# A change to a kernel

A Trainium2 kernel in raw Bass. Each change is traced through the code before it is run; then its result is given, and at the end why.

## The inputs

From the reference program:

~~~python
kernel_name = 'mk_xattn_ffn_d1_seqx_r4_5a5a89'
~~~

The reference program's inputs, by name, type and shape:

~~~text
x: float32 [4, 512, 256]
ctx_1024: float32 [4, 512, 256]
L0_xattn_Wq: float32 [256, 256]
L0_xattn_bq: float32 [256]
L0_xattn_Wk: float32 [256, 256]
L0_xattn_bk: float32 [256]
L0_xattn_Wv: float32 [256, 256]
L0_xattn_bv: float32 [256]
L0_xattn_Wo: float32 [256, 256]
L0_xattn_bo: float32 [256]
L0_ffn_w1: float32 [1024, 256]
L0_ffn_b1: float32 [1024]
L0_ffn_w2: float32 [256, 1024]
L0_ffn_b2: float32 [256]
~~~

## The kernel

This version passes the check below. Parts that the changes do not touch are left out, as marked.

~~~python
from contextlib import ExitStack
import concourse.bass as bass
from concourse import mybir
ALU = mybir.AluOpType
ACT = mybir.ActivationFunctionType
AX = mybir.AxisListType
F32 = mybir.dt.float32
F32R = mybir.dt.float32r
BF16 = mybir.dt.bfloat16
P = 128
B, S, D = 4, 512, 256
H, DH = 16, 16
F = 1024
REACH = 64
EPS = 1e-5
BIG = 3.0e38
C = D // P
TT = S // P
FC = F // P
QB = 32
NB = S // QB
WB = 2 * REACH // QB + 1
WIN = WB * QB
UNITS = 4
HU = H // UNITS
PER_BANK = 3
NWIN = UNITS * NB
STEPS = -(-NWIN // PER_BANK)
AHEAD = 3
RING = 6
TPAD = REACH // QB
TJ = NB + 2 * TPAD
SCALE = DH ** -0.5
C_IDENT, C_QUAD, C_HEAD, C_DELTA, C_EDGE = 0, 128, 256, 264, 296
C_END = C_EDGE + 2 * QB
def windows_of(t):
    return [(n // NB, n % NB, n - PER_BANK * t)
            for n in range(PER_BANK * t, min(PER_BANK * (t + 1), NWIN))]
def runs_of(t):
    out = []
    for u, j, slot in windows_of(t):
        if out and out[-1][0] == u:
            out[-1][2] += 1
        else:
            out.append([u, j, 1, slot])
    return out
def finished_blocks(t):
    out = []
    for u, j, n, _ in runs_of(t):
        before = max(0, j - TPAD)
        after = NB if j + n == NB else max(0, j + n - TPAD)
        if after > before:
            out.append((u, before, after))
    return out
def last_step(u):
    return (NB * (u + 1) - 1) // PER_BANK
class Banks:
    def __init__(self, names):
        self.place, self.uses = {}, [0] * 8
        for name, i in names:
            self.place[name] = (i, self.uses[i])
            self.uses[i] += 1
T1_AT = (9, 12)
FILL_AT = {STEPS: ("k", 0), STEPS + 1: ("q", 0), STEPS + 2: ("q", 1)}
HALF = S // 2
def bank_uses(prefetch, attention=True, weights=False):
    next_scores = [(("scores of next", t), t) for t in range(AHEAD)]
    if not attention:
        return Banks([(("k", 0), 3), (("k", 1), 4), (("norm1_t", 0), 5), (("norm1_t", 1), 0),
                      (("q", 0), 1), (("q", 1), 2), (("v", 0), 3), (("v", 1), 4)] + next_scores)
    names = []
    for t in range(STEPS + AHEAD + 1):
        if AHEAD <= t < STEPS:
            names.append((("scores", t), t % RING))
        for u in range(UNITS):
            if t - AHEAD - 1 == (NB * u) // PER_BANK:
                names.append((("context", u), 6 + u % 2))
        if prefetch and t in T1_AT:
            names.append((("norm1_t", T1_AT.index(t)), (t + 2) % RING))
        if prefetch and t in FILL_AT:
            names.append((FILL_AT[t], t % RING))
    names += [(("k", 1), 1), (("v", 0), 2)] * prefetch + [("alpha1", 3)] * weights
    names += [(("attn_out", i), (4, 5, 3, 0)[i]) for i in range(TT)]
    names += [(("v", 1), 1)] * prefetch + [("alpha2", 5)] * weights
    names += next_scores * prefetch
    names += [(("norm2_t", 0), 3), (("norm2_t", 1), 4)]
    names += [(("hidden", i), (5, 3, 4)[i % 3]) for i in range(FC)]
    return Banks(names + [(("ffn_out", i), 6 + i) for i in range(2)])
DVE_OWN = 60
def xattn_ffn_kernel(nc, x, ctx_t, wq_t, wk_t, wv_t, wo_t, w1_t, w2_t, cols, rows, consts, out):
    START, FIRST = bank_uses(True, attention=False), bank_uses(True, weights=True)
    LOOP, LAST = bank_uses(True), bank_uses(False)
    with ExitStack() as ctx:
        def sb(name, shape, dt=F32):
            return ctx.enter_context(nc.sbuf_tensor(name, shape, dt))
        def sem(name):
            return ctx.enter_context(nc.semaphore(name))
        bank = [ctx.enter_context(nc.psum_tensor(f"bank{i}", [P, 512], F32)) for i in range(8)]
        wq = sb("wq", [P, C, D])
        wk = sb("wk", [P, C, D])
        wv = sb("wv", [P, C, D])
        wo = sb("wo", [P, C, D])
# ... lines 103 to 111 left out
        alpha2 = sb("alpha2", [P, D])
        col = sb("col", [P, 3 * C + FC])
        bo_row = sb("bo_row", [P, D])
        b2_row = sb("b2_row", [P, D])
        const = sb("const", [P, C_END])
        quad_ones = sb("quad_ones", [P, P], F32R)
        ident16 = sb("ident16", [P, P], BF16)
        edge16 = sb("edge16", [P, 2, QB], BF16)
        ones = sb("ones", [P, P])
        minus_half = sb("minus_half", [P, TT])
        eps = sb("eps", [P, TT])
        wait_slot = sb("wait_slot", [P, 1])
        ident = const[:, C_IDENT:C_IDENT + P]
        head_mask = const[:, C_HEAD:C_HEAD + 2 * HU]
        delta = const[:, C_DELTA:C_DELTA + QB]
        bq, bk, bv, b1 = col[:, 0:C], col[:, C:2 * C], col[:, 2 * C:3 * C], col[:, 3 * C:]
        x_in = sb("x_in", [P, TT, D])
        ctx_in = sb("ctx_in", [P, C, S])
        x_bo = sb("x_bo", [P, TT, D])
        stats1 = sb("stats1", [P, TT, 6])
        mv1 = sb("mv1", [P, TT, 2])
        rstd1 = sb("rstd1", [P, TT])
        norm1 = sb("norm1", [P, TT, D])
        norm1_t = sb("norm1_t", [P, C, S])
        q_t = sb("q_t", [P, C, S + 2 * REACH])
        k_t = sb("k_t", [P, C, S])
        v_t = sb("v_t", [P, C, S])
        k_diag = sb("k_diag", [P, UNITS, NB, P])
        v_ones = sb("v_ones", [P, UNITS, NB, P])
        part_max = sb("part_max", [P, 2, TJ, WB])
        neg_max = sb("neg_max", [P, 2, NB])
        max_diag = sb("max_diag", [P, 2, S + 2 * REACH], F32R)
        probs = sb("probs", [P, 3, PER_BANK, WIN])
# ... lines 145 to 155 left out
        hid_lo = sb("hid_lo", [P, 3, S], F32R)
        const_loaded = sem("const_loaded")
        x_loaded = sem("x_loaded")
        ctx_loaded = sem("ctx_loaded")
        wq_loaded, wk_loaded, wv_loaded = sem("wq_loaded"), sem("wk_loaded"), sem("wv_loaded")
        wo_loaded, w12_loaded = sem("wo_loaded"), sem("w12_loaded")
        rows_loaded = sem("rows_loaded")
        y_free = sem("y_free")
        tables_ready = sem("tables_ready")
        zeros_ready = sem("zeros_ready")
        signs_ready = sem("signs_ready")
        abs_ready = sem("abs_ready")
        filled = [sem(f"filled{i}") for i in range(8)]
        emptied = [sem(f"emptied{i}") for i in range(8)]
        dve_done, pool_done = sem("dve_done"), sem("pool_done")
        stats1_ready, rstd1_ready, norm1_ready = sem("stats1_ready"), sem("rstd1_ready"), sem("norm1_ready")
        k_diag_dve, k_diag_pool, v_ready = sem("k_diag_dve"), sem("k_diag_pool"), sem("v_ready")
        x_bo_ready = sem("x_bo_ready")
        max_ready, shifted = sem("max_ready"), sem("shifted")
        half_read = sem("half_read")
        ctx_raw_ready, attn_ready = sem("ctx_raw_ready"), sem("attn_ready")
        x1_b2_ready = sem("x1_b2_ready")
        stats2_ready, rstd2_ready, norm2_ready = sem("stats2_ready"), sem("rstd2_ready"), sem("norm2_ready")
        n2_hi_ready = sem("n2_hi_ready")
        hid_hi_ready, hid_lo_ready = sem("hid_hi_ready"), sem("hid_lo_ready")
        y_ready = sem("y_ready")
        def part(tile_ap, offset, *dims):
            return bass.AP(tile_ap.tensor, tile_ap.offset + offset, [tile_ap.ap[0], *dims])
        def uses_before(plan, b, name):
            if name[0] == "scores" and name[1] < AHEAD:
                name = ("scores of next", name[1])
                if plan is FIRST:
                    plan = START
                else:
# ... lines 190 to 196 left out
        def of_last_row(plan, b, name):
            i, _ = LOOP.place[name]
            assert FIRST.place[name] == LOOP.place[name] and FIRST.uses[i] == LOOP.uses[i]
            return LOOP, b - 1, name
        def wait_filled(eng, plan, b, name):
            i, before = uses_before(plan, b, name)
            eng.wait_ge(filled[i], before + 1)
            return i
        def wait_read(eng, plan, b, name):
            i, before = uses_before(plan, b, name)
            eng.wait_ge(emptied[i], before + 1)
        class Own:
            def __init__(self, eng, done):
                self.eng, self.done, self.base, self.n = eng, done, 0, 0
            def mark(self, ins):
                self.n += 1
                return ins.then_inc(self.done, 1)
            def wait(self):
                self.eng.wait_ge(self.done, self.base + self.n)
            def enter(self, base):
                self.base, self.n = base, 0
        def tokens(dram, offset):
            return bass.AP(dram.tensor, offset, [[D, P], [P * D, TT], [1, D]])
        def features(dram, offset):
            return bass.AP(dram.tensor, offset, [[S, P], [P * S, C], [1, S]])
        block = ctx.enter_context(nc.Block())
        @block.sync
        def _(sp):
            def load_weights(tile, dram, loaded):
                sp.dma_start(tile, dram.rearrange("(c p) n -> p c n", p=P)).then_inc(loaded, 16)
            sp.dma_start(x_in[:, :, :], tokens(x, 0)).then_inc(x_loaded, 16)
            load_weights(wk[:, :, :], wk_t, wk_loaded)
            sp.dma_start(ctx_in[:, :, :], features(ctx_t, 0)).then_inc(ctx_loaded, 16)
            sp.dma_start(const[:, :], consts).then_inc(const_loaded, 16)
            sp.dma_start(col[:, :], cols).then_inc(const_loaded, 16)
            load_weights(wq[:, :, :], wq_t, wq_loaded)
            load_weights(wv[:, :, :], wv_t, wv_loaded)
            sp.dma_start(bo_row[:, :], rows[0:1, :].partition_broadcast(P)).then_inc(rows_loaded, 16)
            sp.dma_start(b2_row[:, :], rows[1:2, :].partition_broadcast(P)).then_inc(rows_loaded, 16)
            load_weights(w1, w1_t, w12_loaded)
            load_weights(w2, w2_t, w12_loaded)
            load_weights(wo[:, :, :], wo_t, wo_loaded)
            def load_row(next_row, rows_done, projected):
                sp.wait_ge(x_bo_ready, rows_done)
                sp.wait_ge(norm1_ready, rows_done)
                sp.wait_ge(v_ready, projected)
                sp.dma_start(x_in[:, :, :], tokens(x, next_row)).then_inc(x_loaded, 16)
                sp.dma_start(ctx_in[:, :, :], features(ctx_t, next_row)).then_inc(ctx_loaded, 16)
            load_row(S * D, 1, C)
            with sp.Fori(1, B - 1) as b:
                next_row = sp.snap(b * (S * D) + S * D)
                rows_done, projected = sp.snap(b + 1), sp.snap(C * b + C)
                load_row(next_row, rows_done, projected)
        @block.gpsimd
        def _(pool):
            own = Own(pool, pool_done)
            def rstd(stats_ready, made, ready, mv, dst, tiles):
                pool.wait_ge(stats_ready, made)
                own.mark(pool.tensor_tensor(dst[:, tiles], mv[:, tiles, 1], eps[:, tiles], ALU.add))
                own.wait()
                pool.tensor_tensor(dst[:, tiles], dst[:, tiles], minus_half[:, tiles],
                                   ALU.pow).then_inc(ready, 1)
            def add_row(dst, src, row, ready):
                pool.tensor_tensor(dst, src, part(row[:, :], 0, [0, TT], [1, D]), ALU.add).then_inc(ready, 1)
            def k_diag_odd(plan, b, m):
                wait_read(pool, plan, b, ("k", m))
                for p in range(HU):
                    dst = k_diag[:, 2 * m + 1, :, QB * p:QB * (p + 1)]
                    keys = k_t[:, m, :].rearrange("r (j k) -> r j k", k=QB)
                    mask = head_mask[:, 2 * p + 1:2 * p + 2]
                    if p == 0:
                        i = pool.tensor_tensor(dst, keys, part(mask, 0, [0, NB], [0, QB]), ALU.mult)
                    else:
                        i = pool.tensor_scalar(dst, keys, mask, 1.0, ALU.mult, ALU.mult)
                i.then_inc(k_diag_pool, 1)
            def add_bv(b, m, half):
                pool.wait_ge(ctx_raw_ready, 2 * C * b + (2 * m + half + 1))
                q = slice(HALF * half, HALF * (half + 1))
                pool.tensor_tensor(attn_t[:, m, q], num[:, m, q], part(bv[:, m:m + 1], 0, [0, HALF]),
                                   ALU.add).then_inc(attn_ready, 1)
            def iteration(plan, b):
                prefetch = plan is not LAST
                if prefetch:
                    rstd(stats1_ready, b + 2, rstd1_ready, mv1, rstd1, slice(0, TT))
                for m in range(C):
                    for half in range(2):
                        add_bv(b, m, half)
                for half in range(2):
                    rstd(stats2_ready, 2 * b + (half + 1), rstd2_ready, mv2, rstd2,
                         slice(TT // 2 * half, TT // 2 * (half + 1)))
                if prefetch:
                    k_diag_odd(plan, b, 0)
                wait_read(pool, plan, b, ("attn_out", TT - 1))
                if plan is FIRST:
                    wait_filled(pool, plan, b, "alpha2")
                add_row(x1_b2, x1[:, :, :], b2_row, x1_b2_ready)
                if prefetch:
                    k_diag_odd(plan, b, 1)
                    add_row(x_bo[:, :, :], x_in[:, :, :], bo_row, x_bo_ready)
            pool.memset(minus_half[:, :], -0.5)
            pool.memset(eps[:, :], EPS)
            pool.memset(ones[:, :], 1.0)
            pool.memset(v_ones[:, :, :, :], 0.0).then_inc(zeros_ready, 1)
            pool.wait_ge(zeros_ready, 1)
            rstd(stats1_ready, 1, rstd1_ready, mv1, rstd1, slice(0, TT))
            pool.wait_ge(const_loaded, 32)
            for m in range(C):
                k_diag_odd(START, 0, m)
            pool.wait_ge(rows_loaded, 32)
            add_row(x_bo[:, :, :], x_in[:, :, :], bo_row, x_bo_ready)
            iteration(FIRST, 0)
            before = own.n
            with pool.Fori(1, B - 1) as b:
                own.enter((b - 1) * 3 + before)
                iteration(LOOP, b)
# ... lines 312 to 315 left out
        def _(act):
            def copy_norm1_t(plan, b, c):
                i = wait_filled(act, plan, b, ("norm1_t", c))
                act.activation(norm1_t[:, c, :], bank[i][:, :], ACT.Identity).then_inc(emptied[i], 1)
            def project_bias(plan, b, kind, m):
                dst, bias = {"q": (q_dst, bq), "k": (k_dst, bk)}[kind]
                i = wait_filled(act, plan, b, (kind, m))
                act.activation(dst[m], bank[i][:, :], ACT.Identity, bias=bias[:, m:m + 1]).then_inc(emptied[i], 1)
            q_dst = [q_t[:, m, REACH:REACH + S] for m in range(C)]
            k_dst = [k_t[:, m, :] for m in range(C)]
            def exp_step(plan, b, t):
                act.wait_ge(shifted, b * STEPS + (t + 1))
                i, _ = uses_before(plan, b, ("scores", t))
                w = WIN * len(windows_of(t))
                act.activation(probs[:, t % 3, :, :].rearrange("p a b -> p (a b)")[:, 0:w],
                               bank[i][:, 0:w], ACT.Exp, scale=SCALE).then_inc(emptied[i], 1)
            def num_den(plan, b, u, half):
                m, r = u // 2, 64 * (u % 2)
                q = slice(HALF * half, HALF * (half + 1))
                i = wait_filled(act, plan, b, ("context", u))
                if u == 2:
                    act.wait_ge(ctx_raw_ready, 2 * C * b + (half + 1))
                act.activation(num[r:r + 64, m, q], bank[i][r:r + 64, q], ACT.Identity)
                act.activation(den[r:r + 64, q], bank[i][64 - r:128 - r, q],
                               ACT.Identity).then_inc(emptied[i] if half else half_read, 1)
            def size_of_weights(n):
                if n == 0:
                    act.wait_ge(signs_ready, 4)
                w = raw[:, C * F // 2 * n:C * F // 2 * (n + 1)]
                act.activation(w, w, ACT.Abs).then_inc(abs_ready, 1)
            def iteration(plan, b):
                prefetch = plan is not LAST
                for t in range(STEPS + 2):
                    if t < STEPS:
                        exp_step(plan, b, t)
                    if prefetch and t + AHEAD in FILL_AT:
                        project_bias(plan, b, *FILL_AT[t + AHEAD])
                    for u in range(UNITS):
                        if t == last_step(u) + 2:
                            num_den(plan, b, u, 0)
                            num_den(plan, b, u, 1)
                    if prefetch and t + AHEAD in T1_AT:
                        copy_norm1_t(plan, b, T1_AT.index(t + AHEAD))
                    if plan is FIRST and 12 <= t < 16:
                        size_of_weights(t - 12)
                    if plan is not FIRST and t == 6:
                        act.wait_ge(y_ready, b)
                        act.dma_start(tokens(out, (b - 1) * (S * D)), y[:, :, :]).then_inc(y_free, 16)
                if prefetch:
                    project_bias(plan, b, "k", 1)
                for c in range(C):
                    i = wait_filled(act, plan, b, ("norm2_t", c))
                    act.activation(n2_hi[:, c, :], bank[i][:, :], ACT.Identity).then_inc(n2_hi_ready, 1)
                if plan is FIRST:
                    wait_read(act, plan, b, "alpha1")
                for i in range(FC):
                    k = wait_filled(act, plan, b, ("hidden", i))
                    act.activation(hid[:, i % 3, :], bank[k][:, :], ACT.Gelu, bias=b1[:, i:i + 1],
                                   scale=alpha1[:, i:i + 1]).then_inc(emptied[k], 1)
                    wait_read(act, plan, b, ("hidden", i))
                    act.activation(hid_hi[:, i % 3, :], hid[:, i % 3, :],
                                   ACT.Identity).then_inc(hid_hi_ready, 1)
            act.wait_ge(const_loaded, 32)
            for m in range(C):
                project_bias(START, 0, "k", m)
            for c in range(C):
                copy_norm1_t(START, 0, c)
            act.wait_ge(tables_ready, 1)
            for m in range(C):
                project_bias(START, 0, "q", m)
            act.sem_inc(y_free, 16)
            iteration(FIRST, 0)
            with act.Fori(1, B - 1) as b:
                iteration(LOOP, b)
            iteration(LAST, B - 1)
            act.wait_ge(y_ready, B)
            act.dma_start(tokens(out, (B - 1) * S * D), y[:, :, :]).then_inc(y_free, 16)
            act.wait_ge(y_free, 16 * B + 16)
        @block.vector
        def _(dve):
            own = Own(dve, dve_done)
            def statistics(src, stats, mv, stats_ready, tiles):
                for t in tiles:
                    own.mark(dve.bn_stats(stats[:, t, :], src[:, t, :]))
                own.wait()
                dve.memset(wait_slot[:, :], 0.0)
                for t in tiles:
                    i = dve.bn_aggr(mv[:, t, :], stats[:, t, :])
                i.then_inc(stats_ready, 1)
            def normalize(src, mv, rstd, dst, rstd_ready, made, ready, tiles):
                dve.wait_ge(rstd_ready, made)
                for t in tiles:
                    i = dve.tensor_scalar(dst[:, t, :], src[:, t, :], mv[:, t, 0:1], rstd[:, t:t + 1],
                                          ALU.subtract, ALU.mult)
                i.then_inc(ready, 1)
            def k_diag_even(plan, b, m, heads):
                wait_read(dve, plan, b, ("k", m))
                for p in heads:
                    i = dve.tensor_scalar(
                        k_diag[:, 2 * m, :, QB * p:QB * (p + 1)],
                        k_t[:, m, :].rearrange("r (j k) -> r j k", k=QB),
                        head_mask[:, 2 * p:2 * p + 1], None, ALU.mult)
                if HU - 1 in heads:
                    i.then_inc(k_diag_dve, 1)
            def v_transpose(plan, b, m):
                i = wait_filled(dve, plan, b, ("v", m))
                dve.transpose(v_t[:, m, :], bank[i][:, :]).then_inc(emptied[i], 1)
            def v_place(plan, b, m, heads):
                wait_read(dve, plan, b, ("v", m))
                for p in heads:
                    r = slice(QB * p, QB * (p + 1))
                    dst = v_ones[r, 2 * m, 0, DH * p:DH * (p + 1)]
                    i = dve.tensor_copy(
                        part(dst, 0, [NB * P + 64, 2], [P, NB], [1, DH]),
                        v_t[r, m, :].rearrange("k (j s d) -> k s j d", j=NB, s=2))
                if HU - 1 in heads:
                    i.then_inc(v_ready, 1)
            def step_max(plan, b, t, rows_on=0):
                i = wait_filled(dve, plan, b, (("scores", "scores of next")[rows_on], t))
                for u, j, n, slot in runs_of(t):
                    own.mark(dve.tensor_reduce(
                        part_max[:, u % 2, j + TPAD:j + TPAD + n, :].rearrange("p a b -> p (a b)"),
                        bank[i][:, WIN * slot:WIN * (slot + n)].rearrange("p (a b) -> p a b", b=QB),
                        AX.X, ALU.max, apply_transpose=True))
                own.wait()
                for u, i0, i1 in finished_blocks(t):
                    first = part_max[:, u % 2, i0, WB - 1:WB]
                    last = own.mark(dve.tensor_reduce(
                        neg_max[:, u % 2, i0:i1],
                        part(first, 0, [WB, i1 - i0], [WB - 1, WB]),
                        AX.X, ALU.max, negate=True))
                own.wait()
                for u, i0, i1 in finished_blocks(t):
                    n = i1 - i0
                    last = dve.tensor_tensor(
                        max_diag[:, u % 2, REACH + QB * i0:REACH + QB * i1].rearrange("p (a b) -> p a b", b=QB),
                        part(delta, 0, [0, n], [1, QB]),
                        part(neg_max[:, u % 2, i0:i1], 0, [1, n], [0, QB]), ALU.mult)
                last.then_inc(max_ready, 1)
            def reciprocal(q):
                own.mark(dve.reciprocal(den[:, q], den[:, q]))
            def divide(m, half):
                own.wait()
                q = slice(HALF * half, HALF * (half + 1))
                dve.tensor_tensor(num[:, m, q], num[:, m, q], den[:, q], ALU.mult).then_inc(ctx_raw_ready, 1)
            def wait_num_den(plan, b, m, half):
                if half:
                    wait_read(dve, plan, b, ("context", 2 * m))
                    wait_read(dve, plan, b, ("context", 2 * m + 1))
                else:
                    dve.wait_ge(half_read, UNITS * b + (2 * m + 2))
            def sign_of_weights(n):
                if n == 0:
                    dve.wait_ge(w12_loaded, 32)
                neg = x1[:, :, :].rearrange("p t d -> p (t d)")
                w = raw[:, TT * D * n:TT * D * (n + 1)]
                sign = (sign1, sign2)[n // 2][:, :, :].rearrange("p a b -> p (a b)")
                if n:
                    dve.wait_ge(signs_ready, n)
                own.mark(dve.tensor_scalar(neg, w, 0.0, None, ALU.is_lt))
                own.wait()
                dve.scalar_tensor_tensor(out=sign[:, TT * D * (n % 2):TT * D * (n % 2 + 1)], in0=w, scalar=0.0,
                                         in1=neg, op0=ALU.is_gt, op1=ALU.subtract).then_inc(signs_ready, 1)
            def mean_size(plan, name, dst, count):
                i = wait_filled(dve, plan, 0, name)
                dve.tensor_scalar(dst[:, :], bank[i][:, 0:dst.shape[1]], 1.0 / count, None,
                                  ALU.mult).then_inc(emptied[i], 1)
            def residual(plan, b, i):
                k = wait_filled(dve, plan, b, ("attn_out", i))
                dve.tensor_tensor(x1[:, i, :], bank[k][:, 0:D], x_bo[:, i, :], ALU.add).then_inc(emptied[k], 1)
            def statistics2(plan, b, half):
                tiles = range(TT // 2 * half, TT // 2 * (half + 1))
                for i in tiles:
                    wait_read(dve, plan, b, ("attn_out", i))
                statistics(x1, stats2, mv2, stats2_ready, tiles)
            def scale_out(plan, b, i):
                k = wait_filled(dve, *of_last_row(plan, b, ("ffn_out", i)))
                dve.tensor_tensor(norm2[:, 2 * i:2 * i + 2, :], bank[k][:, :].rearrange("p (t d) -> p t d", d=D),
                                  part(alpha2[:, :], 0, [0, 2], [1, D]), ALU.mult).then_inc(emptied[k], 1)
            def finish_row(plan, b):
                for i in range(2):
                    wait_read(dve, *of_last_row(plan, b, ("ffn_out", i)))
                dve.wait_ge(x1_b2_ready, b)
                dve.wait_ge(y_free, 16 * b)
                dve.tensor_tensor(y[:, :, :], norm2[:, :, :], x1_b2[:, :, :], ALU.add).then_inc(y_ready, 1)
            def iteration(plan, b):
                prefetch = plan is not LAST
                recip_at = (last_step(1) + AHEAD + 3, last_step(1) + AHEAD + 5)
                if plan is not FIRST:
                    for i in range(2):
                        scale_out(plan, b, i)
                for t in range(AHEAD, STEPS):
                    step_max(plan, b, t)
                    if plan is not FIRST and t == 4:
                        finish_row(plan, b)
                    if prefetch and t == 5:
                        dve.wait_ge(x_loaded, 16 * b + 32)
                        statistics(x_in, stats1, mv1, stats1_ready, range(TT))
                    if prefetch and t == 7:
                        normalize(x_in, mv1, rstd1, norm1, rstd1_ready, b + 2, norm1_ready, range(TT))
                    if plan is FIRST and 8 <= t < 12:
                        sign_of_weights(t - 8)
                    for half in range(2):
                        for piece in range(2):
                            if t == recip_at[half] + piece:
                                if piece == 0:
                                    wait_num_den(plan, b, 0, half)
                                q0 = HALF * half + HALF // 2 * piece
                                reciprocal(slice(q0, q0 + HALF // 2))
                                if piece == 1:
                                    divide(0, half)
                if prefetch:
                    k_diag_even(plan, b, 0, range(HU))
                for half in range(2):
                    wait_num_den(plan, b, 1, half)
# ... lines 531 to 554 left out
                for i in range(FC):
                    if prefetch:
# ... lines 557 to 559 left out
                        elif i < 5:
                            v_place(plan, b, 0, heads)
                        elif i == 5:
                            k_diag_even(plan, b, 1, range(HU))
                        else:
                            v_place(plan, b, 1, heads)
                    dve.wait_ge(hid_hi_ready, b * FC + (i + 1))
                    dve.tensor_tensor(hid_lo[:, i % 3, :], hid[:, i % 3, :], hid_hi[:, i % 3, :].bitcast(F32),
# ... lines 568 to 571 left out
            dve.memset(q_t[:, :, REACH + S:], 0.0)
            dve.wait_ge(x_loaded, 16)
            statistics(x_in, stats1, mv1, stats1_ready, range(TT))
            dve.wait_ge(const_loaded, 32)
            dve.tensor_copy(quad_ones[:, :], const[:, C_QUAD:C_QUAD + P])
            dve.tensor_copy(ident16[:, :], ident)
            dve.tensor_copy(edge16[:, :, :].rearrange("p a b -> p (a b)"),
                            const[:, C_EDGE:C_END]).then_inc(tables_ready, 1)
            normalize(x_in, mv1, rstd1, norm1, rstd1_ready, 1, norm1_ready, range(TT))
            for m in range(C):
                k_diag_even(START, 0, m, range(HU))
            dve.wait_ge(zeros_ready, 1)
            for m in range(C):
                for u in (2 * m, 2 * m + 1):
                    dve.tensor_copy(part(v_ones[:, u, 0, 64 * (1 - u % 2):], 0, [P, NB], [DH, HU], [1, DH]),
                                    part(const[:, C_QUAD:], 0, [0, NB], [QB, HU], [0, DH]))
                v_transpose(START, 0, m)
                v_place(START, 0, m, range(HU))
            for t in range(AHEAD):
                step_max(START, -1, t, 1)
            iteration(FIRST, 0)
            before = own.n
            with dve.Fori(1, B - 1) as b:
                own.enter((b - 1) * DVE_OWN + before)
                iteration(LOOP, b)
                assert own.n == DVE_OWN, own.n
            own.enter((B - 2) * DVE_OWN + before)
            iteration(LAST, B - 1)
            for i in range(2):
# ... lines 601 to 603 left out
        def _(pe):
            def take(plan, b, name):
                i, before = uses_before(plan, b, name)
                if not (isinstance(before, int) and before == 0):
                    pe.wait_ge(emptied[i], before)
                return i
            def transpose_norm(plan, b, kind, src, c, tiles=range(TT)):
                i, _ = uses_before(plan, b, (kind, c))
                if 0 in tiles:
                    take(plan, b, (kind, c))
                for t in tiles:
                    ins = pe.transpose(bank[i][:, P * t:P * (t + 1)], src[:, t, P * c:P * (c + 1)], ident)
                if TT - 1 in tiles:
                    ins.then_inc(filled[i], 1)
            def project(plan, b, kind, m):
                w, src = {"q": (wq, norm1_t), "k": (wk, ctx_in), "v": (wv, ctx_in)}[kind]
                i = take(plan, b, (kind, m))
                for c in range(C):
                    ins = pe.matmul(bank[i][:, :], w[:, c, P * m:P * (m + 1)], src[:, c, :],
                                    start=(c == 0), stop=(c == C - 1))
                ins.then_inc(filled[i], 1)
            def scores(plan, b, t, rows_on=0):
                i = take(plan, b, (("scores", "scores of next")[rows_on], t))
                b = b + rows_on
                n = len(windows_of(t))
                pe.matmul(part(bank[i][:, 0:1], 0, [WIN, n], [WIN - QB, 2], [1, QB]), ident16[:, :],
                          part(edge16[:, 0, 0:1], 0, [0, n], [QB, 2], [1, QB]),
                          start=True, stop=False, skip_group_check=True)
                for u, j, slot in windows_of(t):
                    if j == 0 and u % 2 == 0:
                        pe.wait_ge(k_diag_dve, C * b + (u // 2 + 1))
                    if j == 0 and u % 2 == 1:
                        pe.wait_ge(k_diag_pool, C * b + (u // 2 + 1))
                    w0 = 1 if j < TPAD else 0
                    w1_ = WB - 1 if j >= NB - TPAD else WB
                    ins = pe.matmul(bank[i][:, WIN * slot + QB * w0:WIN * slot + QB * w1_],
                                    k_diag[:, u, j, :], q_t[:, u // 2, QB * (j + w0):QB * (j + w1_)],
                                    start=False, stop=False, skip_group_check=True)
                ins.then_inc(filled[i], 1)
            def shift(plan, b, t):
                i, _ = uses_before(plan, b, ("scores", t))
                u, j, _ = windows_of(t)[-1]
                last = NB * u + min(j + 2 * TPAD, NB - 1)
                pe.wait_ge(max_ready, b * STEPS + (last // PER_BANK + 1))
                for u, j, n, slot in runs_of(t):
                    ins = pe.matmul(bank[i][:, WIN * slot:WIN * (slot + n)], quad_ones[:, :],
                                    part(max_diag[:, u % 2, QB * j:QB * j + 1], 0, [QB, n], [1, WIN]),
                                    start=False, stop=True, skip_group_check=True)
                ins.then_inc(shifted, 1)
            def context(plan, b, t):
                wait_read(pe, plan, b, ("scores", t))
                for u, j, slot in windows_of(t):
                    if j == 0:
                        take(plan, b, ("context", u))
                        pe.wait_ge(v_ready, C * b + (u // 2 + 1))
                    i, _ = uses_before(plan, b, ("context", u))
                    i0, i1 = max(0, j - TPAD), min(NB, j + TPAD + 1)
                    w0 = i0 - j + TPAD
                    ins = pe.matmul(bank[i][:, QB * i0:QB * i1], v_ones[:, u, j, :],
                                    probs[:, t % 3, slot, QB * w0:QB * (w0 + i1 - i0)],
                                    start=(j == 0), stop=(j == NB - 1), skip_group_check=True)
                    if j == NB - 1:
                        ins.then_inc(filled[i], 1)
            def attention_out(plan, b, i):
                pe.wait_ge(attn_ready, 2 * C * b + (2 * C - 1 + i // (TT // 2)))
                k = take(plan, b, ("attn_out", i))
                for m in range(C):
                    ins = pe.matmul(bank[k][:, 0:D], attn_t[:, m, P * i:P * (i + 1)], wo[:, m, :],
                                    start=(m == 0), stop=(m == C - 1))
                ins.then_inc(filled[k], 1)
            def sums_of_sizes(plan, which):
                k = take(plan, 0, which)
                pe.wait_ge(abs_ready, 2 if which == "alpha1" else 4)
                for i in range(FC):
                    if which == "alpha1":
                        for c in range(C):
                            ins = pe.matmul(bank[k][:, i:i + 1], w1[:, c, P * i:P * (i + 1)], ones[:, 0:1],
                                            start=(c == 0), stop=(c == C - 1))
                    else:
                        ins = pe.matmul(bank[k][:, 0:D], ones[:, :], w2[:, i, :],
                                        start=(i == 0), stop=(i == FC - 1))
                ins.then_inc(filled[k], 1)
            def hidden(plan, b, i):
                k = take(plan, b, ("hidden", i))
                for half in (n2_hi, n2_lo):
                    for c in range(C):
                        if i == 0 and half is n2_hi:
                            pe.wait_ge(n2_hi_ready, C * b + (c + 1))
                        if i == 0 and half is n2_lo:
                            wait_read(pe, plan, b, ("norm2_t", c))
                        ins = pe.matmul(bank[k][:, :], sign1[:, c, P * i:P * (i + 1)], half[:, c, :],
                                        start=(c == 0 and half is n2_hi),
                                        stop=(c == C - 1 and half is n2_lo))
                ins.then_inc(filled[k], 1)
            def ffn_out(plan, b, i):
                for half in (hid_hi, hid_lo):
                    pe.wait_ge(hid_hi_ready if half is hid_hi else hid_lo_ready, b * FC + (i + 1))
                    for t in range(TT):
                        k, _ = uses_before(plan, b, ("ffn_out", t // 2))
                        if i == 0 and t % 2 == 0 and half is hid_hi:
                            take(plan, b, ("ffn_out", t // 2))
                        ins = pe.matmul(bank[k][:, D * (t % 2):D * (t % 2 + 1)],
                                        half[:, i % 3, P * t:P * (t + 1)], sign2[:, i, :],
                                        start=(i == 0 and t % 2 == 0 and half is hid_hi),
                                        stop=(i == FC - 1 and half is hid_lo), skip_group_check=True)
                        if i == FC - 1 and t % 2 and half is hid_lo:
                            ins.then_inc(filled[k], 1)
            def iteration(plan, b):
                prefetch = plan is not LAST
                for t in range(AHEAD, STEPS + AHEAD + 1):
                    if AHEAD <= t < STEPS:
                        scores(plan, b, t)
                    if t > AHEAD:
                        context(plan, b, t - AHEAD - 1)
                    if AHEAD <= t < STEPS + AHEAD:
                        shift(plan, b, t - AHEAD)
                    if prefetch and t in T1_AT:
                        if t == T1_AT[0]:
                            pe.wait_ge(norm1_ready, b + 2)
                        transpose_norm(plan, b, "norm1_t", norm1, T1_AT.index(t))
                    if prefetch and t in FILL_AT:
                        if t == STEPS:
                            for c in range(C):
                                wait_read(pe, plan, b, ("norm1_t", c))
                            pe.wait_ge(ctx_loaded, 16 * b + 32)
                        project(plan, b, *FILL_AT[t])
                if plan is FIRST:
                    pe.wait_ge(wo_loaded, 16)
                if prefetch:
                    project(plan, b, "k", 1)
                    project(plan, b, "v", 0)
                if plan is FIRST:
                    sums_of_sizes(plan, "alpha1")
                for i in range(TT):
                    attention_out(plan, b, i)
                if prefetch:
                    project(plan, b, "v", 1)
                if plan is FIRST:
                    sums_of_sizes(plan, "alpha2")
                if prefetch:
                    scores(plan, b, 0, 1)
                for half in range(2):
                    if half and prefetch:
                        for t in range(1, AHEAD):
                            scores(plan, b, t, 1)
                    pe.wait_ge(norm2_ready, 2 * b + (half + 1))
                    for c in range(C):
                        transpose_norm(plan, b, "norm2_t", norm2, c,
                                       range(TT // 2 * half, TT // 2 * (half + 1)))
                for i in range(FC + 2):
                    if i < FC:
                        hidden(plan, b, i)
                    if i >= 2:
                        ffn_out(plan, b, i - 2)
            pe.wait_ge(ctx_loaded, 16)
            pe.wait_ge(wk_loaded, 16)
            for m in range(C):
                project(START, 0, "k", m)
            pe.wait_ge(const_loaded, 32)
            pe.wait_ge(norm1_ready, 1)
            for c in range(C):
                transpose_norm(START, 0, "norm1_t", norm1, c)
            for c in range(C):
                wait_read(pe, START, 0, ("norm1_t", c))
            pe.wait_ge(wq_loaded, 16)
            for m in range(C):
                project(START, 0, "q", m)
            pe.wait_ge(wv_loaded, 16)
            for m in range(C):
                project(START, 0, "v", m)
            for m in range(C):
                wait_read(pe, START, 0, ("q", m))
            pe.wait_ge(tables_ready, 1)
            pe.wait_ge(zeros_ready, 1)
            for t in range(AHEAD):
                scores(START, -1, t, 1)
            iteration(FIRST, 0)
            with pe.Fori(1, B - 1) as b:
                iteration(LOOP, b)
            iteration(LAST, B - 1)
def kernel(x, ctx_1024, L0_xattn_Wq, L0_xattn_bq, L0_xattn_Wk, L0_xattn_bk, L0_xattn_Wv, L0_xattn_bv,
           L0_xattn_Wo, L0_xattn_bo, L0_ffn_w1, L0_ffn_b1, L0_ffn_w2, L0_ffn_b2):
    import numpy as np
    import concourse.bacc as bacc
    from concourse.bass_utils import run_bass_kernel_spmd
    def t(a):
        return np.ascontiguousarray(np.asarray(a).T)
    def by_unit(a):
        a = np.asarray(a)
        shape = a.shape
        return np.ascontiguousarray(a.reshape(C, HU, 2, DH, -1).transpose(0, 2, 1, 3, 4).reshape(shape))
    def columns(a):
        return np.asarray(a).reshape(-1, P).T
    r = np.arange(P)
    k, q = r[:, None] % QB, np.arange(QB)[None, :]
    consts = np.concatenate([
        np.eye(P), r[:, None] // QB == r[None, :] // QB, r[:, None] // DH == np.arange(2 * HU)[None, :],
        k == q, np.where(k > q, -BIG, 0.0), np.where(q > k, -BIG, 0.0)], axis=1).astype(np.float32)
    arrays = {
# ... lines 803 to 814 left out
    args = [nc.dram_tensor(name, a.shape, mybir.dt.from_np(a.dtype), kind="ExternalInput").ap()
            for name, a in arrays.items()]
    out = nc.dram_tensor("y_out", (B, S, D), F32, kind="ExternalOutput").ap()
# ... lines 818 to 821 left out
~~~

## The check

Each version is built for the chip and then run in the instruction-level simulator with its race detector on. The run must end, and the outputs must be finite and agree with the reference within bounds. A version can fail by a data race, a semaphore race, a deadlock, NaN or inf, wrong values, a read of memory that it has not written, or a refusal by the build. The simulator fills memory that was never written with NaN and refuses most reads of bytes that still belong to an earlier tile.

## Change 1, to the kernel above

~~~diff
--- before.py
+++ after.py
@@ -66,8 +66,8 @@
 def bank_uses(prefetch, attention=True, weights=False):
     next_scores = [(("scores of next", t), t) for t in range(AHEAD)]
     if not attention:
-        return Banks([(("k", 0), 3), (("k", 1), 4), (("norm1_t", 0), 5), (("norm1_t", 1), 0),
-                      (("q", 0), 1), (("q", 1), 2), (("v", 0), 3), (("v", 1), 4)] + next_scores)
+        return Banks([(("k", 0), 3), (("norm1_t", 0), 5), (("norm1_t", 1), 0), (("k", 1), 4),
+                      (("q", 0), 1), (("v", 0), 5)] + next_scores + [(("q", 1), 3), (("v", 1), 4)])
     names = []
     for t in range(STEPS + AHEAD + 1):
         if AHEAD <= t < STEPS:
@@ -86,6 +86,7 @@
     names += [(("norm2_t", 0), 3), (("norm2_t", 1), 4)]
     names += [(("hidden", i), (5, 3, 4)[i % 3]) for i in range(FC)]
     return Banks(names + [(("ffn_out", i), 6 + i) for i in range(2)])
+WARM_UP = 12
 DVE_OWN = 60
 def xattn_ffn_kernel(nc, x, ctx_t, wq_t, wk_t, wv_t, wo_t, w1_t, w2_t, cols, rows, consts, out):
     START, FIRST = bank_uses(True, attention=False), bank_uses(True, weights=True)
@@ -120,7 +121,7 @@
         ones = sb("ones", [P, P])
         minus_half = sb("minus_half", [P, TT])
         eps = sb("eps", [P, TT])
-        wait_slot = sb("wait_slot", [P, 1])
+        wait_slot = sb("wait_slot", [P, 2])
         ident = const[:, C_IDENT:C_IDENT + P]
         head_mask = const[:, C_HEAD:C_HEAD + 2 * HU]
         delta = const[:, C_DELTA:C_DELTA + QB]
@@ -162,7 +163,7 @@
         rows_loaded = sem("rows_loaded")
         y_free = sem("y_free")
         tables_ready = sem("tables_ready")
-        zeros_ready = sem("zeros_ready")
+        ones_ready, zeros_ready = sem("ones_ready"), sem("zeros_ready")
         signs_ready = sem("signs_ready")
         abs_ready = sem("abs_ready")
         filled = [sem(f"filled{i}") for i in range(8)]
@@ -225,10 +226,7 @@
             def load_weights(tile, dram, loaded):
                 sp.dma_start(tile, dram.rearrange("(c p) n -> p c n", p=P)).then_inc(loaded, 16)
             sp.dma_start(x_in[:, :, :], tokens(x, 0)).then_inc(x_loaded, 16)
-            load_weights(wk[:, :, :], wk_t, wk_loaded)
             sp.dma_start(ctx_in[:, :, :], features(ctx_t, 0)).then_inc(ctx_loaded, 16)
-            sp.dma_start(const[:, :], consts).then_inc(const_loaded, 16)
-            sp.dma_start(col[:, :], cols).then_inc(const_loaded, 16)
             load_weights(wq[:, :, :], wq_t, wq_loaded)
             load_weights(wv[:, :, :], wv_t, wv_loaded)
             sp.dma_start(bo_row[:, :], rows[0:1, :].partition_broadcast(P)).then_inc(rows_loaded, 16)
@@ -295,10 +293,11 @@
                     add_row(x_bo[:, :, :], x_in[:, :, :], bo_row, x_bo_ready)
             pool.memset(minus_half[:, :], -0.5)
             pool.memset(eps[:, :], EPS)
-            pool.memset(ones[:, :], 1.0)
-            pool.memset(v_ones[:, :, :, :], 0.0).then_inc(zeros_ready, 1)
-            pool.wait_ge(zeros_ready, 1)
+            pool.memset(ones[:, :], 1.0).then_inc(ones_ready, 1)
+            pool.memset(v_ones[:, 0:UNITS // 2, :, :], 0.0).then_inc(zeros_ready, 1)
+            pool.wait_ge(ones_ready, 1)
             rstd(stats1_ready, 1, rstd1_ready, mv1, rstd1, slice(0, TT))
+            pool.memset(v_ones[:, UNITS // 2:, :, :], 0.0).then_inc(zeros_ready, 1)
             pool.wait_ge(const_loaded, 32)
             for m in range(C):
                 k_diag_odd(START, 0, m)
@@ -375,11 +374,16 @@
                     wait_read(act, plan, b, ("hidden", i))
                     act.activation(hid_hi[:, i % 3, :], hid[:, i % 3, :],
                                    ACT.Identity).then_inc(hid_hi_ready, 1)
+            act.dma_start(wk[:, :, :], wk_t.rearrange("(c p) n -> p c n", p=P)).then_inc(wk_loaded, 16)
+            act.dma_start(const[:, :], consts).then_inc(const_loaded, 16)
+            act.dma_start(col[:, :], cols).then_inc(const_loaded, 16)
+            act.wait_ge(ones_ready, 1)
+            act.activation(wait_slot[:, 1:2], ones[:, 0:1], ACT.Exp)
             act.wait_ge(const_loaded, 32)
-            for m in range(C):
-                project_bias(START, 0, "k", m)
+            project_bias(START, 0, "k", 0)
             for c in range(C):
                 copy_norm1_t(START, 0, c)
+            project_bias(START, 0, "k", 1)
             act.wait_ge(tables_ready, 1)
             for m in range(C):
                 project_bias(START, 0, "q", m)
@@ -398,7 +402,7 @@
                 for t in tiles:
                     own.mark(dve.bn_stats(stats[:, t, :], src[:, t, :]))
                 own.wait()
-                dve.memset(wait_slot[:, :], 0.0)
+                dve.memset(wait_slot[:, 0:1], 0.0)
                 for t in tiles:
                     i = dve.bn_aggr(mv[:, t, :], stats[:, t, :])
                 i.then_inc(stats_ready, 1)
@@ -420,6 +424,11 @@
             def v_transpose(plan, b, m):
                 i = wait_filled(dve, plan, b, ("v", m))
                 dve.transpose(v_t[:, m, :], bank[i][:, :]).then_inc(emptied[i], 1)
+            def v_ones_set(m):
+                dve.wait_ge(zeros_ready, m + 1)
+                for u in (2 * m, 2 * m + 1):
+                    dve.tensor_copy(part(v_ones[:, u, 0, 64 * (1 - u % 2):], 0, [P, NB], [DH, HU], [1, DH]),
+                                    part(const[:, C_QUAD:], 0, [0, NB], [QB, HU], [0, DH]))
             def v_place(plan, b, m, heads):
                 wait_read(dve, plan, b, ("v", m))
                 for p in heads:
@@ -513,6 +522,12 @@
                         statistics(x_in, stats1, mv1, stats1_ready, range(TT))
                     if prefetch and t == 7:
                         normalize(x_in, mv1, rstd1, norm1, rstd1_ready, b + 2, norm1_ready, range(TT))
+                    if plan is FIRST and t == 4:
+                        k_diag_even(START, 0, 1, range(HU))
+                    if plan is FIRST and t == 5:
+                        v_ones_set(1)
+                    if plan is FIRST and t == 6:
+                        v_place(START, 0, 1, range(HU))
                     if plan is FIRST and 8 <= t < 12:
                         sign_of_weights(t - 8)
                     for half in range(2):
@@ -578,17 +593,14 @@
             dve.tensor_copy(edge16[:, :, :].rearrange("p a b -> p (a b)"),
                             const[:, C_EDGE:C_END]).then_inc(tables_ready, 1)
             normalize(x_in, mv1, rstd1, norm1, rstd1_ready, 1, norm1_ready, range(TT))
-            for m in range(C):
-                k_diag_even(START, 0, m, range(HU))
-            dve.wait_ge(zeros_ready, 1)
-            for m in range(C):
-                for u in (2 * m, 2 * m + 1):
-                    dve.tensor_copy(part(v_ones[:, u, 0, 64 * (1 - u % 2):], 0, [P, NB], [DH, HU], [1, DH]),
-                                    part(const[:, C_QUAD:], 0, [0, NB], [QB, HU], [0, DH]))
-                v_transpose(START, 0, m)
-                v_place(START, 0, m, range(HU))
-            for t in range(AHEAD):
-                step_max(START, -1, t, 1)
+            k_diag_even(START, 0, 0, range(HU))
+            v_ones_set(0)
+            v_transpose(START, 0, 0)
+            step_max(START, -1, 0, 1)
+            step_max(START, -1, 1, 1)
+            step_max(START, -1, 2, 1)
+            v_place(START, 0, 0, range(HU))
+            v_transpose(START, 0, 1)
             iteration(FIRST, 0)
             before = own.n
             with dve.Fori(1, B - 1) as b:
@@ -713,6 +725,12 @@
                 for t in range(AHEAD, STEPS + AHEAD + 1):
                     if AHEAD <= t < STEPS:
                         scores(plan, b, t)
+                    if prefetch and t in FILL_AT:
+                        if t == STEPS:
+                            for c in range(C):
+                                wait_read(pe, plan, b, ("norm1_t", c))
+                            pe.wait_ge(ctx_loaded, 16 * b + 32)
+                        project(plan, b, *FILL_AT[t])
                     if t > AHEAD:
                         context(plan, b, t - AHEAD - 1)
                     if AHEAD <= t < STEPS + AHEAD:
@@ -721,12 +739,6 @@
                         if t == T1_AT[0]:
                             pe.wait_ge(norm1_ready, b + 2)
                         transpose_norm(plan, b, "norm1_t", norm1, T1_AT.index(t))
-                    if prefetch and t in FILL_AT:
-                        if t == STEPS:
-                            for c in range(C):
-                                wait_read(pe, plan, b, ("norm1_t", c))
-                            pe.wait_ge(ctx_loaded, 16 * b + 32)
-                        project(plan, b, *FILL_AT[t])
                 if plan is FIRST:
                     pe.wait_ge(wo_loaded, 16)
                 if prefetch:
@@ -755,28 +767,30 @@
                         hidden(plan, b, i)
                     if i >= 2:
                         ffn_out(plan, b, i - 2)
+            pe.wait_ge(ones_ready, 1)
+            for i in range(WARM_UP):
+                pe.matmul(bank[7][:, 0:P], ones[:, :], ones[:, :], start=True, stop=True)
             pe.wait_ge(ctx_loaded, 16)
             pe.wait_ge(wk_loaded, 16)
-            for m in range(C):
-                project(START, 0, "k", m)
+            project(START, 0, "k", 0)
             pe.wait_ge(const_loaded, 32)
             pe.wait_ge(norm1_ready, 1)
             for c in range(C):
                 transpose_norm(START, 0, "norm1_t", norm1, c)
+            project(START, 0, "k", 1)
             for c in range(C):
                 wait_read(pe, START, 0, ("norm1_t", c))
             pe.wait_ge(wq_loaded, 16)
-            for m in range(C):
-                project(START, 0, "q", m)
+            project(START, 0, "q", 0)
             pe.wait_ge(wv_loaded, 16)
-            for m in range(C):
-                project(START, 0, "v", m)
-            for m in range(C):
-                wait_read(pe, START, 0, ("q", m))
+            project(START, 0, "v", 0)
+            wait_read(pe, START, 0, ("q", 0))
             pe.wait_ge(tables_ready, 1)
-            pe.wait_ge(zeros_ready, 1)
             for t in range(AHEAD):
                 scores(START, -1, t, 1)
+            project(START, 0, "q", 1)
+            project(START, 0, "v", 1)
+            wait_read(pe, START, 0, ("q", 1))
             iteration(FIRST, 0)
             with pe.Fori(1, B - 1) as b:
                 iteration(LOOP, b)
~~~

### Trace

1. Hunks in order.
 - START's bank list is reordered: k0→3, norm1_t0→5, norm1_t1→0, k1→4, q0→1, v0→5, next scores 0..2→banks 0..2, q1→3, v1→4.
 - `WARM_UP = 12` is new; `wait_slot` grows to [P, 2]; semaphore `ones_ready` is new.
 - SP loses the loads of `wk`, `const` and `col`; ACT issues them instead.
 - Pool: `v_ones` is zeroed in two halves, `zeros_ready` reaches 2, and `rstd` sits behind `ones_ready`.
 - ACT: an Exp into `wait_slot[:, 1:2]`; k1's copy moves behind the norm1_t copies.
 - DVE: `wait_slot[:, 0:1]` in statistics; `v_ones_set(m)` is new; inside FIRST, `k_diag_even(START, 0, 1)` at t == 4, `v_ones_set(1)` at t == 5, `v_place(START, 0, 1)` at t == 6; the START sequence is shortened.
 - PE: the fill projections move before `context`; 12 warm-up matmuls into bank 7; START projections are reordered, and the wait on `zeros_ready` goes.

2. START bank counts. Bank 0: norm1_t1, scores0. Bank 1: q0, scores1. Bank 2: scores2. Bank 3: k0, q1. Bank 4: k1, v1. Bank 5: norm1_t0, v0. Does PE issue in that order within each bank? It issues k0, norm1_t0, norm1_t1, k1, q0, v0, scores 0..2, q1, v1, which matches. v0 takes bank 5 at `emptied[5] >= 1`, given by ACT's norm1_t0 copy. q1 takes bank 3 at 1, after ACT's k0 copy. v1 takes bank 4 at 1, after ACT's k1 copy. The body of `uses_before` is partly left out; assuming that FIRST builds on START's totals, scores 3, 4 and 5 need `emptied` of 2 in banks 3, 4 and 5. Those increments come from q1 (ACT), v1 (`v_transpose(START, 0, 1)`) and v0 (`v_transpose(START, 0, 0)`), all before iteration(FIRST) on their engines.

3. Moved loads. Two DMAs from ACT add 16 each to `const_loaded`, and every wait asks for 32, the full total. `wk_loaded` has one DMA and a wait of 16. The sum of 32 cannot be met by part of both, so the shared semaphore is sound.

4. ACT's Exp reads `ones[:, 0:1]` after `ones_ready >= 1` and writes column 1 of `wait_slot`. DVE's memset writes column 0 only. These are disjoint bytes, and no printed line reads column 1.

5. Warm-up. PE reads `ones` after `ones_ready` and writes [128, 128] fp32 into bank 7, 512 bytes per partition, within one bank. Does another engine touch bank 7 then? Its first later use is ("context", 1), whose group begins with `start=(j == 0)` on PE. The Trainium skill's PSUM page says matmul writes land in issue order, so that start follows the warm-up. No reader exists in between.

6. Pool and `v_ones`. Half 0 is zeroed first and half 1 after `rstd`; `v_ones_set(m)` waits `zeros_ready >= m + 1`. Does PE lose its guard with the removed wait? PE reads `v_ones` only in `context`, behind `v_ready >= C * b + (u // 2 + 1)`, and that increment follows `v_ones_set(m)` on DVE. Units 0 and 1 need 1, units 2 and 3 need 2. `eps` and `minus_half` were issued before `ones` on Pool and each core handles its own partitions in sequence.

7. DVE START: k_diag_even 0 gives `k_diag_dve` = 1; then v_ones_set(0), v_transpose 0, step_max 0, 1, 2, v_place 0 (`v_ready` = 1), v_transpose 1. Scores 0..2 cover windows 0..8, all of unit 0, so `k_diag_dve >= 1` suffices. v_transpose 1 needs v1 projected, which PE does after q1. Neither needs later DVE work. ACT's q1 copy waits only on `tables_ready` and filled[3]. START completes, with `v_ready` at 1, not 2.

8. FIRST, b = 0, NB = 16, STEPS = 22. At t = 3 PE issues scores 3 and shift 0, which needs `max_ready >= 3` (last = 6, 6 // 3 + 1); START gave 3. At t = 4: scores 4, context 0 (`v_ready >= 1`, held), shift 1, which needs last = 9, so 4, given by step_max 3. Scores 5 follows, needing `k_diag_pool >= 1` for unit 1. DVE therefore gets through step_max 3 and 4, then `k_diag_even(START, 0, 1)`, which waits `emptied[4] >= 1` and raises `k_diag_dve` to 2. Step_max 5 is reachable.

9. Unit 2 begins at window 32, step 10, so `k_diag_dve >= 2` from t = 4 would be early enough. Context of step 10 at t = 14 needs `v_ready >= 2`, nominally given at t = 6. Against PE alone the postponement looks harmless. Does anything else wait on `v_ready`?

10. SP does: `load_row(S * D, 1, C)` runs `sp.wait_ge(x_bo_ready, 1)`, `sp.wait_ge(norm1_ready, 1)`, `sp.wait_ge(v_ready, 2)` and only then starts the DMA of `x_in` with `.then_inc(x_loaded, 16)`. Before it `x_loaded` is 16, from the first load. The value 32 thus needs `v_ready` = 2.

11. Who waits for 32? DVE, in iteration(FIRST, 0): `if prefetch and t == 5: dve.wait_ge(x_loaded, 16 * b + 32)`. FIRST is not LAST, so prefetch is true. In that same trip the new `v_ones_set(1)` stands below this wait, and `v_place(START, 0, 1, range(HU))` comes one trip later, at t == 6. That `v_place` is the second increment of `v_ready`. The cycle: DVE at t = 5 waits for x_loaded 32; SP waits for v_ready 2 before issuing that DMA; v_ready 2 waits for DVE to pass t = 5.

12. Can another line supply it? `i.then_inc(v_ready, 1)` is printed only in `v_place`. The other calls are START m = 0 (already counted) and those in the later FC loop of iteration, past t = 5 on the same engine. `x_loaded` is incremented only by SP's first load and `load_row`. The left-out parts of DVE's iteration lie after the t loop. In the version before, START called `v_place` for both m, so v_ready was 2 before FIRST. The cycle stands, and no timing avoids it.

13. PE's moved fill. At t = 22 `project` takes bank 4, last used by scores 16; exp 16 needs shift 16, issued at t = 19. The norm1_t copies come from ACT at t = 6 and 9. ACT's exp 19 precedes its k0 copy and needs shift 19, which PE reaches after the projection, with no return dependency. At t = 23 and 24, banks 5 and 0 depend on exp 17 and 18, from shifts 17 and 18, issued earlier. No second cycle here.

14. Weighing. No race or illegal operand turned up on the path up to DVE's t = 5. The wait cycle between DVE and SP is certain on every schedule: x_loaded stays at 16 and v_ready at 1. PE then stalls on `max_ready` and ACT on `shifted`. The forecast is a deadlock in the first attention iteration.

Verdict before the run: it deadlocks (chance of passing: 2 in 100).

### Result

The version deadlocked.

~~~text
DeadlockException: Deadlock detected!
simulate(): machine quiescent with 73 timeline(s) still parked — deadlock:
  core 0 I-116: parked on SemWait { wait: SyncWait { sync_type: semaphore, id: 133, ant_name: Some("stats1_ready"), wait_mode: sem_ge_imm, wait_value: Some(2), wait_reg: None }, receive_overhead_ns: 35 }
  core 0 I-1857: parked on SemWait { wait: SyncWait { sync_type: semaphore, id: 140, ant_name: Some("max_ready"), wait_mode: sem_ge_imm, wait_value: Some(8), wait_reg: None }, receive_overhead_ns: 29 }
[cut]
~~~

## Trying a fix

Steps 10 to 12 found it. I-116, `stats1_ready` at 2, is Pool's `rstd` behind DVE's blocked `statistics`; I-1857, `max_ready` at 8, is PE's shift 5, DVE having given 6. The message is cut. Both `v_ones_set(1)` and its `v_place` must precede the `x_loaded` wait.

~~~diff
--- before.py
+++ after.py
@@ -525,7 +525,7 @@
                     if plan is FIRST and t == 4:
                         k_diag_even(START, 0, 1, range(HU))
-                    if plan is FIRST and t == 5:
+                    if plan is FIRST and t == 3:
                         v_ones_set(1)
-                    if plan is FIRST and t == 6:
+                    if plan is FIRST and t == 4:
                         v_place(START, 0, 1, range(HU))
                     if plan is FIRST and 8 <= t < 12:
~~~

`v_ready` reaches 2 in trip 4, so SP can start `load_row` and `x_loaded` can reach 32 before trip 5 needs it. The earlier work waits only on `zeros_ready` 2 and `emptied[4]` 2, both supplied without DVE's later trips. The DVE own counts stay unchanged. The remaining risk is a race in the reordered start, or in left-out lines, that the deadlock hid; the printed orders speak against it. Chance of passing: 88 in 100.

The patched version passed the check.

The run confirms that `v_ready` 2 ahead of trip 5 ends the deadlock; it was not run on a chip. The patch cures the fault and gives up only two trips of the postponement. "Must precede" is too strong: `load_row` could cure it too, since of its two loads only that of `ctx_in`, which the v projections read, needs the `v_ready` wait. The other hunks passed together, and none is proven alone.

## Why change 1 failed

The code decides this case: a producer must not stand behind a wait that its own increment has to release, even when another engine lies between. In the kernel before the change, both START calls of `v_place` came before the attention loop, so the first `load_row`, which waits for `v_ready` 2, did not depend on any trip of DVE's attention loop.

A chip would be harmed too (not run): the semaphore waits are in the program and can never be met, and the Trainium skill's page on debugging hangs lists unsatisfiable waits as a cause of kernel hangs.

The trace in hindsight. The forecast before the first run was right. Steps 10 to 12 decided it, by following `v_ready` to its second waiter, SP, and from there to `x_loaded` and DVE. These counts hold when recounted: START totals of 2 in banks 3, 4 and 5; step 10 holding windows 30 to 32; shift 0 needing 3 and shift 1 needing 4; exp 16 needing shift 16 at t = 19. Step 2 rested on the partly left-out `uses_before`, and step 12 on left-out parts of DVE's `iteration`, which lie past the t loop. The patched version keeps the new bank order, the warm-up and the moved fill, and it passed, so no fault in them showed in the simulator.

To carry over. When a semaphore's producer is postponed into a later loop, list every engine that waits on it, DMA-issuing ones included. Then check whether any of them feeds a wait that stands ahead of the producer's new place.
